# A change to a kernel

A Trainium2 kernel in Tile for eight cores. Each change is traced through the code before it is run; then its result is given, and at the end why.

## The inputs

From the reference program:

~~~python
kernel_name = 'mk_xattn_seq_d1_seqx_r4_fa4a87'
_drawn_inputs = setup_float32
def setup_float32(seed: int=0):
    np.random.seed(seed)
    _w = jnp.asarray
    def _rec_inputs():
        import jax
        import jax.numpy as jnp
        _rk = jax.random.key(0)
        x = -0.000125 + 0.9999 * jax.random.normal(jax.random.fold_in(_rk, 1), (16, 128, 1024), jnp.float32)
        _lenS = 128 - jax.random.randint(jax.random.fold_in(_rk, 7), (16,), 0, max(1, 128 // 4) + 1, jnp.int32)
        _lenS2 = 128 - jax.random.randint(jax.random.fold_in(_rk, 8), (16,), 0, max(1, 128 // 4) + 1, jnp.int32)
        _ctx_4096P = jax.random.normal(jax.random.fold_in(_rk, 11), (16, 16, 1024), jnp.float32)
        _ctx_4096c = jax.random.dirichlet(jax.random.fold_in(_rk, 511), 0.3 * jnp.ones((16,), jnp.float32), (16, 128))
        _ctx_4096t = jnp.einsum('bsk,bkd->bsd', _ctx_4096c, _ctx_4096P)
        _ctx_4096t = _ctx_4096t * jax.lax.rsqrt(jnp.mean(jnp.square(_ctx_4096t)) + 1e-12) * 0.953939
        ctx_4096 = -1.52775e-05 + 0.999936 * (_ctx_4096t + 0.3 * jax.random.normal(jax.random.fold_in(_rk, 611), (16, 128, 1024), jnp.float32))
        return (x, ctx_4096)
    x, ctx_4096 = _rec_inputs()
    def _L0_xattn_setup():
        import jax, jax.numpy as jnp
        import numpy as np
        B, C, N, H = (16, 128, 1024, 8)
        key = jax.random.key(0)
        ks = jax.random.split(key, 10)
        s = 0.02
        return {'rgb_emb': jax.random.normal(ks[0], (B, C, N), jnp.float32), 'geo_emb': jax.random.normal(ks[1], (B, C, N), jnp.float32), 'wq_rgb': jax.random.normal(ks[2], (C, C), jnp.float32) * s, 'wk_rgb': jax.random.normal(ks[3], (C, C), jnp.float32) * s, 'wv_rgb': jax.random.normal(ks[4], (C, C), jnp.float32) * s, 'wq_point': jax.random.normal(ks[5], (C, C), jnp.float32) * s, 'wk_point': jax.random.normal(ks[6], (C, C), jnp.float32) * s, 'wv_point': jax.random.normal(ks[7], (C, C), jnp.float32) * s, 'proj_r2p': jax.random.normal(ks[8], (C, C), jnp.float32) * s, 'proj_p2r': jax.random.normal(ks[9], (C, C), jnp.float32) * s}
    _L0_xattn_all = _L0_xattn_setup()
    _L0_xattn_in = {k: v for k, v in _L0_xattn_all.items() if k in ('wq_rgb', 'wk_rgb', 'wv_rgb', 'wq_point', 'wk_point', 'wv_point', 'proj_r2p', 'proj_p2r')}
    del _L0_xattn_all
    return {'x': x, 'ctx_4096': ctx_4096, 'L0_xattn_wq_rgb': _L0_xattn_in['wq_rgb'], 'L0_xattn_wk_rgb': _L0_xattn_in['wk_rgb'], 'L0_xattn_wv_rgb': _L0_xattn_in['wv_rgb'], 'L0_xattn_wq_point': _L0_xattn_in['wq_point'], 'L0_xattn_wk_point': _L0_xattn_in['wk_point'], 'L0_xattn_wv_point': _L0_xattn_in['wv_point'], 'L0_xattn_proj_r2p': _L0_xattn_in['proj_r2p'], 'L0_xattn_proj_p2r': _L0_xattn_in['proj_p2r']}
def setup_float32(seed=0):
    import zlib
    import numpy as np
    out = dict(_drawn_inputs(seed))
    spreads = {}
    factors = {'L0_xattn_wq_rgb': 8.0,
     'L0_xattn_wk_rgb': 8.0,
     'L0_xattn_wv_rgb': 5.733,
     'L0_xattn_wq_point': 8.0,
     'L0_xattn_wk_point': 8.0,
     'L0_xattn_wv_point': 6.041,
     'L0_xattn_proj_r2p': 5.559,
     'L0_xattn_proj_p2r': 5.836}
    for name, (base, spread) in spreads.items():
        noise = np.random.default_rng([zlib.crc32(name.encode()), seed]).standard_normal(out[name].shape)
        drawn = base * np.exp(spread * noise) if base else spread * noise
        out[name] = jnp.asarray(drawn.astype(out[name].dtype))
    for name, factor in factors.items():
        out[name] = (out[name] * factor).astype(out[name].dtype)
    return out
def setup_inputs():
    return {k: jnp.asarray(v).astype(jnp.bfloat16) for k, v in setup_float32(0).items()}
~~~

## The kernel

This version passes the check below.

~~~python
import itertools
import concourse.bass as bass
import concourse.tile as tile
from concourse import mybir
from concourse.libnrt import PhysicalAddress, TRN2_NUM_CORES_PER_NODE
from concourse.replica_groups import get_dma_mask_from_physical, logical_to_physical_core_id
BF = mybir.dt.bfloat16
F32 = mybir.dt.float32
ACTF = mybir.ActivationFunctionType
ALU = mybir.AluOpType
AX = mybir.AxisListType
ENG = mybir.EngineType
C, N, D = 128, 1024, 16
NB = 2
HALF = 512
BIG = -(2.0 ** 100)
def input_shard_spec():
    return {
        "x": (("core_a", "core_b", "hbm"), None, None),
        "ctx_4096": (("core_a", "core_b", "hbm"), None, None),
    }
def kernel(tc, ins, outs):
    nc = tc.nc
    x, g, out = ins["x"], ins["ctx_4096"], outs[0]
    W = {k[len("L0_xattn_"):]: v for k, v in ins.items() if k.startswith("L0_xattn_")}
    sl = [slice(0, HALF), slice(HALF, N)]
    quads = [slice(32 * q, 32 * q + 32) for q in range(4)]
    with (
        tc.sbuf_pool(name="const", bufs=1) as cp,
        tc.sbuf_pool(name="data", bufs=1) as dp,
        tc.psum_pool(name="bank", bufs=1) as pp,
    ):
        recv = [[dp.tile([C, N], BF, name=f"recv{r}_{b}") for b in range(NB)] for r in range(1, 8)]
        flat_recv = [t for row in recv for t in row]
        xs = [dp.tile([C, N], BF, name=f"x{b}") for b in range(NB)]
        gs = [dp.tile([C, N], BF, name=f"g{b}") for b in range(NB)]
        ot = [[dp.tile([C, HALF], BF, name=f"o{b}_{h}") for h in range(2)] for b in range(NB)]
        wt = {k: cp.tile([C, C], BF, name=f"n_{k}") for k in
              ("wq_rgb", "wk_rgb", "wk_point", "wq_point", "proj_p2r", "proj_r2p", "wv_point", "wv_rgb")}
        ident = cp.tile([C, C], BF, name="ident")
        mask = cp.tile([C, 2 * D], BF, name="mask")
        mfull = cp.tile([C, C], BF, name="mfull")
        junk = cp.tile([C, HALF], BF, name="junk")
        QK = [cp.tile([C, C], BF, name=f"QK{i}") for i in range(2)]
        KQ = cp.tile([C, 2, C], BF, name="KQ")
        PT = cp.tile([C, 2, C], BF, name="PT")
        sums = ((0, 0), (0, 1), (1, 0))
        xg = {bh: cp.tile([C, HALF], BF, name=f"xg{bh[0]}{bh[1]}") for bh in sums}
        VT = cp.tile([C, 2, C], BF, name="VT")
        groups = [
            [(1, 0, 0)], [(2, 0, 0)], [(1, 0, 1)], [(4, 0, 0)], [(5, 0, 0), (6, 0, 0)], [(3, 0, 0), (4, 0, 1)],
            [(5, 0, 1), (7, 0, 0), (2, 0, 1)], [(3, 0, 1)], [(6, 0, 1)], [(7, 0, 1)],
            [(1, 1, 0)], [(2, 1, 0), (4, 1, 0), (1, 1, 1)], [(5, 1, 0), (6, 1, 0), (3, 1, 0)],
            [(4, 1, 1), (5, 1, 1), (7, 1, 0)], [(2, 1, 1), (3, 1, 1)], [(6, 1, 1)], [(7, 1, 1)],
        ]
        sem_of = {p: i for i, gr in enumerate(groups) for p in gr}
        uid = itertools.count()
        def bank(i, shape, dt=F32):
            return pp.tile(shape, dt, name=f"bank{next(uid)}", offset=i * 2048)
        def dcopy(dst, src):
            nc.vector.tensor_copy(dst, src)
        def acopy(dst, src):
            nc.scalar.copy(dst, src)
        class Batch:
            def __init__(self, b):
                self.b = b
                t = lambda shape, nm, dt=BF: dp.tile(shape, dt, name=f"{nm}_{b}")
                self.xT = [t([C, 4, C], f"xT{h}") for h in range(2)]
                self.gT = ([t([C, 4, C], f"gT{h}") for h in range(2)] if b else
                           [t([C, 4, 4, 32], f"gT{h}") for h in range(2)])
                self.M = t([C, C], "M")
                self.T = [t([C, C], f"T{i}") for i in range(2)]
                self.nm = [t([C, 1], f"nm{i}", F32) for i in range(2)]
                self.ssum = [t([C, 1], f"ss{i}", F32) for i in range(2)]
                self.rs = [t([C, 1], f"rs{i}", F32) for i in range(2)]
                self.A = [t([C, 2 * D], f"A{i}") for i in range(2)]
                self.At = [t([C, 2 * D], f"At{i}") for i in range(2)]
                self.B = [t([C, C], f"B{i}") for i in range(2)]
                self.V = [[t([C, HALF], f"V{i}{h}") for h in range(2)] for i in range(2)]
                self.po, self.po_bank, self.pc, self.addend = {}, {}, {}, {}
            def tr(self, which, lo, n, bk):
                src = (xs, gs)[which][self.b]
                p = bank(bk, [C, n, C], BF)
                for k in range(n):
                    nc.tensor.transpose(p[:, k, :], src[:, (lo + k) * C:(lo + k + 1) * C], ident[:])
                return p
            def tr_rows(self, which, lo, rows, bks, pre=0):
                src = (xs, gs)[which][self.b]
                nt = C // rows // len(bks)
                ps = [bank(bk, [C, nt, 2 * HALF], BF) for bk in bks]
                for k in range(-pre, 4):
                    for r in range(C // rows):
                        rs = slice(rows * r, rows * r + rows)
                        d, t = ((512, junk[rs, 0:C]) if k < 0 else
                                (k * rows, src[rs, (lo + k) * C:(lo + k + 1) * C]))
                        nc.tensor.transpose(ps[r // nt][:, r % nt, d:d + rows], t, ident[rs, rs])
                return [p[:, :, 0:4 * rows].rearrange("p r (k q) -> p k r q", q=rows) for p in ps]
            def mm_M(self, pms, lo, n):
                for p, cs in zip(pms, (slice(0, 80), slice(80, C))):
                    for k in range(lo, lo + n):
                        nc.tensor.matmul(p[:], lhsT=self.xT[k // 4][:, k % 4, :], rhs=self.gT[k // 4][:, k % 4, cs],
                                         start=(k == 0), stop=(k == 7))
            def mm_M2(self, pms, lo, n):
                for p, qs in zip(pms, (slice(0, 3), slice(3, 4))):
                    for k in range(lo, lo + n):
                        nc.tensor.matmul(p[:], lhsT=self.xT[k // 4][:, k % 4, :], rhs=self.gT[k // 4][:, qs, k % 4, :],
                                         start=(k == 0), stop=(k == 7))
            def mm_T(self, i, bk):
                p = bank(bk, [C, C])
                nc.tensor.matmul(p[:], lhsT=self.M[:], rhs=QK[i][:], start=True, stop=True)
                return p
            def mm_mask(self, bk):
                p = bank(bk, [C, 2 * D])
                nc.tensor.matmul(p[:], lhsT=ident[:], rhs=mask[:], start=True, stop=False)
                return p
            def mm_S(self, i, p, masked=True):
                for q in quads:
                    if not masked:
                        nc.tensor.matmul(p[q, :], lhsT=ident[:, q], rhs=mask[:], start=True, stop=False)
                    l, r = (self.T[0][:, q], KQ[:, 0, q]) if i == 0 else (KQ[:, 1, q], self.T[1][:, q])
                    nc.tensor.matmul(p[q, :], lhsT=l, rhs=r, start=False, stop=True)
            def rmax(self, i, p):
                nc.vector.tensor_reduce(out=self.nm[i][:], in_=p[:], axis=AX.X, op=ALU.max, negate=True)
            def exp(self, i, p):
                nc.scalar.activation(out=self.A[i][:], in_=p[:], func=ACTF.Exp, bias=self.nm[i][:],
                                     accum_out=self.ssum[i][:])
            def tA(self, i):
                nc.vector.transpose(self.At[i][:], self.A[i][:])
            def recip(self, i):
                nc.vector.reciprocal(self.rs[i][:], self.ssum[i][:])
            def mm_B(self, i, bk):
                p = bank(bk, [C, C])
                for q in quads:
                    nc.tensor.matmul(p[q, :], lhsT=self.At[i][q, :], rhs=PT[q, i, :], start=True, stop=True)
                return p
            def evB(self, i, p):
                if i == 0:
                    nc.vector.tensor_scalar_mul(self.B[0][:], p[:], self.rs[0][:])
                else:
                    nc.scalar.activation(out=self.B[1][:], in_=p[:], func=ACTF.Copy, scale=self.rs[1][:])
            def mm_V(self, i, h, bk, part=None, into=None):
                r_ = (part if isinstance(part, slice) else
                      slice(0, HALF) if part is None else slice(part * 256, part * 256 + 256))
                s_ = slice(h * HALF + r_.start, h * HALF + r_.stop)
                p = bank(bk, [C, s_.stop - s_.start]) if into is None else into
                dst = p[:] if into is None else p[:, r_]
                nc.tensor.matmul(dst, lhsT=VT[:, i, :], rhs=(gs, xs)[i][self.b][:, s_], start=True, stop=True)
                return p
            def evV(self, eng, i, h, p, part=None):
                s_ = (part if isinstance(part, slice) else
                      slice(0, HALF) if part is None else slice(part * 256, part * 256 + 256))
                eng(self.V[i][h][:, s_], p[:, s_] if p.shape[-1] == HALF else p[:])
            def piece(self, name, h, c0, c1, bk):
                self.pc[name] = (h, slice(c0, c1))
                self.po_bank[name] = bk
            def resid(self, name, bare_x=False):
                h, cs = self.pc[name]
                w = cs.stop - cs.start
                full = slice(h * HALF + cs.start, h * HALF + cs.stop)
                self.po[name] = bank(self.po_bank[name], [C, w])
                if (self.b, h) in sums:
                    srcs = (xg[self.b, h][:, cs],)
                elif bare_x:
                    srcs, self.addend[name] = (gs[self.b][:, full],), xs[self.b][:, full]
                else:
                    srcs = (xs[self.b][:, full], gs[self.b][:, full])
                for i, src in enumerate(srcs):
                    nc.tensor.matmul(self.po[name][:], lhsT=ident[:], rhs=src, start=(i == 0), stop=False)
            def mm_out(self, names, order=(0, 1)):
                for i in order:
                    for name in names:
                        h, cs = self.pc[name]
                        first = name not in self.po
                        if first:
                            self.po[name] = bank(self.po_bank[name], [C, cs.stop - cs.start])
                            self.addend[name] = xg[self.b, h][:, cs]
                        nc.tensor.matmul(self.po[name][:], lhsT=self.B[i][:], rhs=self.V[i][h][:, cs],
                                         start=first, stop=(i == order[1]))
            def ev_out(self, eng, name):
                h, cs = self.pc[name]
                if name in self.addend:
                    nc.vector.tensor_tensor(out=ot[self.b][h][:, cs], in0=self.po[name][:], in1=self.addend[name],
                                            op=ALU.add)
                else:
                    eng(ot[self.b][h][:, cs], self.po[name][:])
        def wtr(names, bk):
            p = bank(bk, [C, len(names), C], BF)
            for i, k in enumerate(names):
                nc.tensor.transpose(p[:, i, :], wt[k][:], ident[:])
            return p
        def fill(n, cols=256):
            for _ in range(n):
                nc.tensor.matmul(pj[:, 0:cols], lhsT=junk[:, 0:C], rhs=junk[:, 0:cols], start=True, stop=True)
        with tc.manual_schedule(engines={ENG.PE, ENG.DVE, ENG.Activation, ENG.SP, ENG.Pool}):
            nc.sync.dma_start(out=xs[0][:, sl[0]], in_=x[0, :, sl[0]])
            nc.sync.dma_start(out=gs[0][:, sl[0]], in_=g[0, :, sl[0]])
            nc.sync.dma_start(out=xs[0][:, sl[1]], in_=x[0, :, sl[1]])
            nc.sync.dma_start(out=gs[0][:, sl[1]], in_=g[0, :, sl[1]])
            for k in ("wq_rgb", "wk_rgb", "wk_point", "wq_point", "proj_p2r"):
                nc.sync.dma_start(out=wt[k][:], in_=W[k][:, :])
            nc.sync.dma_start(out=xs[1][:], in_=x[1, :, :])
            nc.sync.dma_start(out=gs[1][:], in_=g[1, :, :])
            nc.scalar.preload_act_table(ACTF.Exp)
            nc.vector.memset(junk[:], 0.0)
            nc.vector.memset(ident[:], 0.0)
            nc.vector.memset(mfull[:], 0.0)
            nc.gpsimd.affine_select(out=ident[:], in_=ident[:], compare_op=ALU.not_equal, fill=1.0, base=0,
                                    pattern=[[-1, C]], channel_multiplier=1)
            m4 = mfull[:].rearrange("p (a b) -> p a b", b=D)
            nc.gpsimd.affine_select(out=m4, in_=m4, compare_op=ALU.is_ge, fill=BIG, base=0,
                                    pattern=[[-D, 8], [0, D]], channel_multiplier=1)
            nc.gpsimd.affine_select(out=m4, in_=m4, compare_op=ALU.is_ge, fill=BIG, base=D - 1,
                                    pattern=[[D, 8], [0, D]], channel_multiplier=-1)
            for k in ("wv_rgb", "wv_point", "proj_r2p"):
                nc.gpsimd.dma_start(out=wt[k][:], in_=W[k][:, :])
            def add_residuals(b, h):
                nc.gpsimd.tensor_tensor(out=xg[b, h][:], in0=xs[b][:, sl[h]], in1=gs[b][:, sl[h]], op=ALU.add)
            add_residuals(0, 0)
            add_residuals(0, 1)
            with tc.collective(replica_groups=[list(range(8))], shared_outs=[t[:] for t in flat_recv], sems=len(groups)) as cc:
                add_residuals(1, 0)
                pj = bank(6, [C, HALF])
                fill(3, 512)
                fill(1, 384)
                for q in quads:
                    nc.vector.tensor_copy(mask[q, :], mfull[q, q])
                a = Batch(0)
                for p in ((0, 0, 0, 114, 0), (1, 0, 114, 396, 3), (5, 0, 396, 512, 1), (2, 1, 0, 288, 7), (3, 1, 288, 416, 4), (4, 1, 416, 512, 6)):
                    a.piece(*p)
                def rows_of(t, n):
                    return t.rearrange("p k (r q) -> p k r q", r=n)
                (p,) = a.tr_rows(0, 0, 64, (0,))
                dcopy(rows_of(a.xT[0][:], 2), p)
                p, p_ = a.tr_rows(1, 0, 64, (2, 3), 3)
                dcopy(a.gT[0][:, 0:2], p[:, :, 0].rearrange("p k (n q) -> p n k q", q=32))
                acopy(a.gT[0][:, 2:4], p_[:, :, 0].rearrange("p k (n q) -> p n k q", q=32))
                (p,) = a.tr_rows(0, 4, 64, (4,), 3)
                dcopy(rows_of(a.xT[1][:], 2), p)
                p, p_ = a.tr_rows(1, 4, 32, (0, 6), 3)
                acopy(a.gT[1][:, 0:2], p.rearrange("p k r q -> p r k q"))
                dcopy(a.gT[1][:, 2:4], p_.rearrange("p k r q -> p r k q"))
                pms = [bank(2, [C, 96]), bank(4, [C, 32])]
                pqk0 = wtr(("wq_rgb",), 3)
                dcopy(QK[0][:], pqk0[:, 0, :])
                a.mm_M2(pms, 0, 4)
                a.mm_M2(pms, 4, 4)
                dcopy(a.M[:, 0:96], pms[0][:])
                acopy(a.M[:, 96:C], pms[1][:])
                pqk1 = wtr(("wk_rgb",), 0)
                dcopy(QK[1][:], pqk1[:, 0, :])
                pv1 = wtr(("wv_rgb",), 5)
                acopy(VT[:, 1, :], pv1[:, 0, :])
                pv0 = wtr(("wv_point",), 1)
                dcopy(VT[:, 0, :], pv0[:, 0, :])
                pkq = wtr(("wk_point", "wq_point"), 6)
                nc.vector.tensor_scalar_mul(KQ[:, 0], pkq[:, 0, :], 0.25)
                s0 = a.mm_mask(7)
                ppt = bank(3, [C, 2, C], BF)
                nc.tensor.transpose(ppt[:, 1, :], wt["proj_r2p"][:], ident[:])
                t0 = [bank(2, [C, 80]), bank(4, [C, 48])]
                for p, cs in zip(t0, (slice(0, 80), slice(80, C))):
                    nc.tensor.matmul(p[:], lhsT=a.M[:], rhs=QK[0][:, cs], start=True, stop=True)
                nc.tensor.transpose(ppt[:, 0, :], wt["proj_p2r"][:], ident[:])
                t1 = a.mm_T(1, 0)
                va, vb = slice(0, 384), slice(384, HALF)
                v10a = a.mm_V(1, 0, 5, va)
                acopy(a.T[0][:, 0:80], t0[0][:])
                dcopy(a.T[0][:, 80:C], t0[1][:])
                acopy(a.T[1][:], t1[:])
                nc.vector.tensor_scalar_mul(KQ[:, 1], pkq[:, 1, :], 0.25)
                dcopy(PT[:], ppt[:])
                a.mm_S(0, s0)
                s1 = bank(2, [C, 2 * D])
                a.mm_S(1, s1, False)
                a.evV(acopy, 1, 0, v10a, va)
                a.rmax(0, s0)
                a.rmax(1, s1)
                v10b = a.mm_V(1, 0, 4, vb)
                a.evV(dcopy, 1, 0, v10b, vb)
                v00 = a.mm_V(0, 0, 1)
                v11 = a.mm_V(1, 1, 6)
                v01 = bank(5, [C, HALF])
                a.mm_V(0, 1, 5, 0, v01)
                a.exp(0, s0)
                a.exp(1, s1)
                a.tA(0)
                a.recip(0)
                a.tA(1)
                a.recip(1)
                b0 = a.mm_B(0, 7)
                b1 = a.mm_B(1, 2)
                a.mm_V(0, 1, 5, 1, v01)
                a.resid(1)
                a.resid(3)
                a.evV(acopy, 0, 0, v00)
                a.evB(0, b0)
                a.evB(1, b1)
                for j in (slice(0, 288), slice(288, HALF)):
                    a.evV(dcopy, 1, 1, v11, j)
                    a.evV(acopy, 0, 1, v01, j)
                a.mm_out((0, 1, 5))
                a.mm_out((2,), (1, 0))
                a.mm_out((3,), (1, 0))
                a.resid(4)
                a.mm_out((4,), (1, 0))
                c = Batch(1)
                for p in ((0, 0, 0, 124, 0), (1, 0, 124, 388, 1), (5, 0, 388, 512, 6), (2, 1, 0, 256, 4), (3, 1, 256, 512, 5)):
                    c.piece(*p)
                px0 = [c.tr(0, 2 * j, 2, (2, 5)[j]) for j in range(2)]
                pg0 = [c.tr(1, 2 * j, 2, (0, 1)[j]) for j in range(2)]
                px1 = [c.tr(0, 4 + 2 * j, 2, (3, 7)[j]) for j in range(2)]
                pg1 = [c.tr(1, 4 + lo, n, bk) for lo, n, bk in ((0, 2, 6), (2, 1, 2), (3, 1, 0))]
                a.ev_out(dcopy, 0)
                a.ev_out(acopy, 1)
                a.ev_out(dcopy, 5)
                a.ev_out(dcopy, 2)
                a.ev_out(acopy, 3)
                a.ev_out(acopy, 4)
                dcopy(c.xT[0][:, 0:2, :], px0[0][:])
                acopy(c.xT[0][:, 2:4, :], px0[1][:])
                dcopy(c.gT[0][:, 0:2, :], pg0[0][:])
                acopy(c.gT[0][:, 2:4, :], pg0[1][:])
                dcopy(c.xT[1][:, 0:2, :], px1[0][:])
                acopy(c.xT[1][:, 2:4, :], px1[1][:])
                dcopy(c.gT[1][:, 0:2, :], pg1[0][:])
                dcopy(c.gT[1][:, 2:3, :], pg1[1][:])
                acopy(c.gT[1][:, 3:4, :], pg1[2][:])
                v10 = bank(4, [C, HALF])
                c.mm_V(1, 0, 4, 0, v10)
                c.evV(acopy, 1, 0, v10, 0)
                pms = [bank(5, [C, 80]), bank(1, [C, 48])]
                for lo in (0, 4, 6, 7):
                    c.mm_M(pms, lo, {0: 4, 4: 2}.get(lo, 1))
                acopy(c.M[:, 0:80], pms[0][:])
                dcopy(c.M[:, 80:C], pms[1][:])
                c.mm_V(1, 0, 4, 1, v10)
                c.evV(acopy, 1, 0, v10, 1)
                v00 = c.mm_V(0, 0, 6)
                c.evV(dcopy, 0, 0, v00)
                s0 = c.mm_mask(3)
                s1 = c.mm_mask(7)
                t0 = c.mm_T(0, 0)
                t1 = c.mm_T(1, 1)
                v11 = c.mm_V(1, 1, 5)
                acopy(c.T[0][:], t0[:])
                acopy(c.T[1][:], t1[:])
                c.mm_S(0, s0)
                c.mm_S(1, s1)
                v01a = c.mm_V(0, 1, 2, 0)
                c.evV(acopy, 1, 1, v11, 0)
                c.rmax(0, s0)
                c.rmax(1, s1)
                c.resid(2, True)
                v01b = c.mm_V(0, 1, 6, 1)
                c.resid(1)
                c.exp(0, s0)
                c.exp(1, s1)
                c.tA(0)
                c.recip(0)
                c.tA(1)
                c.recip(1)
                c.evV(acopy, 1, 1, v11, 1)
                c.evV(acopy, 0, 1, v01b, 1)
                b0 = c.mm_B(0, 3)
                b1 = c.mm_B(1, 7)
                c.resid(3)
                c.evB(0, b0)
                c.evV(dcopy, 0, 1, v01a, 0)
                c.evB(1, b1)
                c.mm_out((0, 1, 5))
                c.mm_out((2, 3))
                c.ev_out(dcopy, 0)
                c.ev_out(acopy, 1)
                c.ev_out(dcopy, 5)
                c.ev_out(dcopy, 2)
                c.ev_out(acopy, 3)
                for arm in tc.SwitchCoreId([ENG.Pool, ENG.SP], n=TRN2_NUM_CORES_PER_NODE):
                    cc.wait_entry_barrier(synchronizes=[])
                    rank = arm.logical % 8
                    base = arm.logical - rank
                    tgt = PhysicalAddress.from_phys(logical_to_physical_core_id(base, arm.node_id_4, trn_type="TRN2"))
                    if rank == 0:
                        waited = set()
                        def wait(r, b, h):
                            i = sem_of[(r, b, h)]
                            if i in waited:
                                return
                            waited.add(i)
                            n = 0
                            for r_, b_, h_ in groups[i]:
                                src = logical_to_physical_core_id(base + r_, arm.node_id_4, trn_type="TRN2")
                                n += get_dma_mask_from_physical(src, tgt.phys).bit_count()
                            cc.wait_inc(cc.sems[i], n,
                                        acquire=[recv[r_ - 1][b_][:, sl[h_]] for r_, b_, h_ in groups[i]])
                        def store(eng, r, b, h):
                            if r:
                                wait(r, b, h)
                            src = recv[r - 1][b][:, sl[h]] if r else ot[b][h][:]
                            eng.dma_start(out=out[r * NB + b, :, sl[h]], in_=src)
                        sp, pl = nc.sync, nc.gpsimd
                        for eng, r, b, h in (
                            (sp, 0, 0, 0), (sp, 0, 0, 1), (sp, 1, 0, 0), (sp, 2, 0, 0), (pl, 1, 0, 1), (sp, 4, 0, 0),
                            (pl, 5, 0, 0), (pl, 6, 0, 0), (sp, 3, 0, 0), (pl, 4, 0, 1), (sp, 5, 0, 1), (pl, 7, 0, 0),
                            (sp, 2, 0, 1), (sp, 3, 0, 1), (sp, 6, 0, 1), (sp, 0, 1, 0),
                            (pl, 7, 0, 1), (sp, 0, 1, 1), (sp, 1, 1, 0), (sp, 2, 1, 0), (pl, 4, 1, 0), (sp, 1, 1, 1),
                            (sp, 5, 1, 0), (pl, 6, 1, 0), (sp, 3, 1, 0), (pl, 4, 1, 1), (sp, 5, 1, 1), (pl, 7, 1, 0),
                            (pl, 2, 1, 1), (sp, 3, 1, 1), (sp, 6, 1, 1), (sp, 7, 1, 1),
                        ):
                            store(eng, r, b, h)
                    else:
                        mask_e = get_dma_mask_from_physical(arm.pa.phys, tgt.phys)
                        for b in range(NB):
                            for h in range(2):
                                cc.remote_dma(recv[rank - 1][b][:, sl[h]], ot[b][h][:],
                                              remote_sem=cc.sems[sem_of[(rank, b, h)]],
                                              pid=tgt.pnc, routing_id=tgt.rid, dma_engine_mask=mask_e)
            nc.sync.keepalive_nop([nc.sync.lower_ap(t[:]) for t in flat_recv])
            nc.sync.clobber_nop([nc.sync.lower_ap(t[:]) for row in ot for t in row])
~~~

## The check

Each version is built for the chip and then run in the instruction-level simulator with its race detector on. The run must end, and the outputs must be finite and agree with the reference within bounds. A version can fail by a data race, a semaphore race, a deadlock, NaN or inf, wrong values, a read of memory that it has not written, or a refusal by the build. The simulator fills memory that was never written with NaN and refuses most reads of bytes that still belong to an earlier tile. Tile gives a tile its slot at its first write; tiles of one tag take their slots in the order in which the code first writes them, while other ready work may be reordered; a deadlock over slots is found when the kernel is built.

## Change 1, to the kernel above

~~~diff
--- before.py
+++ after.py
@@ -262,7 +262,7 @@
                     nc.tensor.matmul(p[:], lhsT=a.M[:], rhs=QK[0][:, cs], start=True, stop=True)
                 nc.tensor.transpose(ppt[:, 0, :], wt["proj_p2r"][:], ident[:])
                 t1 = a.mm_T(1, 0)
-                va, vb = slice(0, 384), slice(384, HALF)
+                va, vb = slice(0, 352), slice(352, HALF)
                 v10a = a.mm_V(1, 0, 5, va)
                 acopy(a.T[0][:, 0:80], t0[0][:])
                 dcopy(a.T[0][:, 80:C], t0[1][:])
@@ -293,10 +293,11 @@
                 a.resid(1)
                 a.resid(3)
                 a.evV(acopy, 0, 0, v00)
+                a.evV(dcopy, 1, 1, v11, slice(0, 36))
                 a.evB(0, b0)
                 a.evB(1, b1)
                 for j in (slice(0, 288), slice(288, HALF)):
-                    a.evV(dcopy, 1, 1, v11, j)
+                    a.evV(dcopy, 1, 1, v11, slice(max(j.start, 36), j.stop))
                     a.evV(acopy, 0, 1, v01, j)
                 a.mm_out((0, 1, 5))
                 a.mm_out((2,), (1, 0))
~~~

### Trace

1. The hunks, in order.
 - `va, vb` move from 0:384 / 384:512 to 0:352 / 352:512. This touches V[1][0] of batch 0, the bank 5 tile `v10a` and the bank 4 tile `v10b`.
 - A new `a.evV(dcopy, 1, 1, v11, slice(0, 36))` is added. It reads bank 6 and writes V[1][1][:, 0:36] on DVE.
 - The loop's copy becomes `slice(max(j.start, 36), j.stop)` for the same tiles. No semaphore, tag or collective line changes.

2. Do the new widths agree with the tiles? In `mm_V(1, 0, 5, va)`, `r_` is 0:352 and `s_` is 0:352, so `p = bank(bk, [C, 352])`, 1408 bytes of a 2048-byte bank. The moving operand is `xs[0][:, 0:352]`. For `vb`, `s_` is 352:512 and the tile is [C,160], 640 bytes. In `evV`, `p.shape[-1]` is 352 or 160, not 512, so the source is `p[:]`. The destinations are V[1][0][:, 0:352] and [:, 352:512]. Shapes match and the two writes cover 512 columns exactly.

3. Does a consumer of V[1][0] see both parts? Pieces are 0:114, 114:396 and 396:512. Piece 1 straddles the border, at 352 now and 384 before. Piece 5 lies wholly in the second part. `a.mm_out((0, 1, 5))` stands after both `evV` calls in the code, so the tracked read-after-write edges cover the ACT writer (0:352) and the DVE writer (352:512).

4. Does resizing disturb banks 5 and 4? Bank 5 held `pv1`, read by `acopy(VT[:, 1, :], ...)`, and the matmul reads that VT slice, so it follows the copy anyway. The next owner `v01` is first written after `a.evV(acopy, 1, 0, v10a, va)`. Bank 4 held `t0[1]`, read by `dcopy(a.T[0][:, 80:C], t0[1][:])` before `v10b` is written. Later `a.resid(3)` takes bank 4, after the DVE copy of `v10b`. Each release precedes its next writer in the code, and the edge is drawn from those accesses.

5. The new copy: `v11 = a.mm_V(1, 1, 6)` has `part=None`, giving a [C,512] tile with all columns written by one matmul. `evV` takes `s_ = part`, and the width 512 selects `p[:, 0:36]`. Source and destination are both 36 columns. DVE may read fp32 from PSUM and write bf16 to SBUF.

6. The loop by hand, both trips.
 - j = 0:288 gives max(0,36) = 36, so 36:288 is copied from v11. ACT copies v01 0:288.
 - j = 288:512 gives max(288,36) = 288, so 288:512 is copied.
 - With 0:36 the union is 0:512, without gap or overlap. Offset 36 is 144 bytes in fp32 and 72 bytes in bf16; the Trainium skill asks for element-size alignment, which holds.

7. Can the earlier position stall DVE? The new copy sits after `a.recip(1)` and before `evB(0, b0)`. It waits for the v11 matmul, which PE issues before `b0` and before any `exp` result is needed. That matmul needs VT[:,1], xs[0] and the release of bank 6 from `pkq`; both `pkq` readers (KQ[:,0] and KQ[:,1]) are earlier DVE lines. PE does not need a later DVE line to reach it. No cycle forms.

8. Could two engines meet in bank 6 during the new copy? The Trainium skill says a collision is per bank and quadrant between engines. The ACT neighbours read bank 1 (`v00`) and bank 5 (`v01`), and `evB(1)` reads bank 2. PE's next use of bank 6 is `a.resid(4)`, after all three v11 copies in the code; the new tile waits on every accessor. The old tile's release covers the third reader too.

9. Readers of V[1][1]: pieces 2 (0:288), 3 (288:416) and 4 (416:512) all come after the loop. Piece 2 now depends on two DVE writes, both earlier and tracked.

10. Weighing: values are unchanged, since only copy boundaries and matmul column splits move. The riskiest new access is the 36-column read of bank 6 ahead of `evB`, closed by the matmul dependency and by `resid(4)` standing after every v11 copy. The forecast is a pass.

Verdict before the run: it passes the check (chance of passing: 96 in 100).

### Result

The version passed the check.

## Why change 1 passed

A near version read memory that it had not written, or went out of bounds:

~~~text
concourse.bass_interp.WorkerFailure: Worker process crashed during simulation: 1 (exit code 1), 2 (exit code 1), 3 (exit code 1), 4 (exit code 1), 5 (exit code 1), 6 (exit code 1), 7 (exit code 1), 8 (exit code 1)
Worker 1 raised RuntimeError: Attempt to read data for sbuf tensor V01_0_209 (id: 68) accessed memory that's partially uninitialized
(The other workers' errors are in this exception's `raised`, and on stderr.)
~~~

From that version to this one:

~~~diff
--- before.py
+++ after.py
@@ -297,6 +297,6 @@
                 a.evB(0, b0)
                 a.evB(1, b1)
-                for j in (slice(36, 288), slice(288, HALF)):
-                    a.evV(dcopy, 1, 1, v11, j)
+                for j in (slice(0, 288), slice(288, HALF)):
+                    a.evV(dcopy, 1, 1, v11, slice(max(j.start, 36), j.stop))
                     a.evV(acopy, 0, 1, v01, j)
                 a.mm_out((0, 1, 5))
~~~

The place most exposed is the shared loop over `j`. It serves two tiles: the DVE copy of `v11` into V[1][1] and `acopy` of `v01` into V[0][1]. The early copy takes columns 0:36 of V[1][1] only, so only the DVE side may start at 36. The line `a.evV(dcopy, 1, 1, v11, slice(max(j.start, 36), j.stop))` trims just that copy, while `for j in (slice(0, 288), slice(288, HALF))` leaves `a.evV(acopy, 0, 1, v01, j)` at 0:288 and 288:512. V[1][1] is covered by 0:36, 36:288 and 288:512, V[0][1] by 0:288 and 288:512.

The near version put 36 into the loop's own slice. Then `acopy` wrote V[0][1] from 36 to 512, and columns 0:36 had no writer. `mm_out((2,), (1, 0))` reads `self.V[i][h][:, cs]` with i = 0, h = 1, columns 0:288. The message names `V01_0_209`, which is V, i = 0, h = 1, batch 0, "partially uninitialized". It does not name the reading instruction; that matmul is the likely one, since no other reader takes columns 0:36.

The deciding rule, that every column a plain matmul reads must first be written, comes from the check and the message; the columns come from the code.

The trace in hindsight. The forecast was right. Step 6 decided it: it ran both trips and recorded that "ACT copies v01 0:288", with the second trip's range left at j = 288:512, and found the union for V[1][1] to be 0:512. The new split of V[1][0], 352 plus 160 columns, recounts to 512, and offset 36 is 144 bytes in fp32 and 72 in bf16. Step 10 names the bank 6 read as the riskiest access, whereas the near version broke at V[0][1], which step 6 covers in passing. The result settles for the simulator the doubts about bank reuse, a stall and coverage; a chip run is not run.

To carry over. When part of one tile's copy is moved out of a loop that copies two tiles over the same slice, add up the columns written for each tile separately, against the columns its matmuls read.
